# A change to a kernel

A Trainium2 kernel in Tile for eight cores. Each change is traced through the code before it is run; then its result is given, and at the end why.

## The inputs

From the reference program:

~~~python
kernel_name = 'mk_adaln_d1_jaxref_r4_345ef3'
~~~

The reference program's inputs, by name, type and shape, before any split over the cores:

~~~text
L0_attn_x: bfloat16 [16, 512, 256]
L0_attn_w_qkv: bfloat16 [256, 768]
L0_attn_w_proj: bfloat16 [256, 256]
L0_attn_b_proj: bfloat16 [256]
L0_ffn_router_weight: bfloat16 [16, 256]
L0_ffn_router_bias: bfloat16 [16]
L0_ffn_w_gate: bfloat16 [16, 128, 256]
L0_ffn_w_up: bfloat16 [16, 128, 256]
L0_ffn_w_down: bfloat16 [16, 256, 128]
L0_c: bfloat16 [16, 256]
L0_wmod: bfloat16 [256, 1536]
~~~

## The kernel

This version passes the check below.

~~~python
from contextlib import ExitStack
import numpy as np
import concourse.tile as tile
from concourse import mybir
F32 = mybir.dt.float32
BF = mybir.dt.bfloat16
ALU = mybir.AluOpType
AF = mybir.ActivationFunctionType
SHARD = ("core_a", "core_b", "hbm")
GROUPS = [list(range(8))]
NB, S, D, H, E = 2, 512, 256, 16, 16
def input_shard_spec():
    return {
        "L0_attn_x": (SHARD, None, None),
        "L0_c": (SHARD, None),
        "L0_ffn_w_gate": (SHARD, None, None),
        "L0_ffn_w_up": (SHARD, None, None),
        "L0_ffn_w_down": (SHARD, None, None),
    }
def _trig():
    inv = (1.0 / np.float32(10000.0) ** (np.arange(0, 16, 2, dtype=np.float32) / np.float32(16))).astype(np.float32)
    ang = (np.arange(S, dtype=np.float32)[None, :] * inv[:, None]).astype(np.float32)
    c, s = np.cos(ang), np.sin(ang)
    return np.tile(np.concatenate([c, c, s, s], 0), (4, 1)).astype(np.float32)
def _fold():
    r = np.arange(128)
    return ((r[:, None] // 32 == r[None, :] // 32) & (r[:, None] % 16 == r[None, :] % 16)).astype(np.float32)
CHUNKS = [(0, 0), (0, 1), (1, 0), (1, 1)]
def kernel(tc, ins, outs):
    nc = tc.nc
    V, G, A, T = nc.vector, nc.gpsimd, nc.scalar, nc.tensor
    x_in, c_in = ins["L0_attn_x"], ins["L0_c"]
    out = outs[0]
    out_v = out[:, :, :].rearrange("(r b) (c t p) f -> b c t p r f", b=2, c=2, t=2, p=128)
    npbf = mybir.dt.np(BF)
    trig_d = nc.inline_tensor(_trig(), name="trig_tab")
    fold_d = nc.inline_tensor(_fold().astype(npbf), name="fold_tab")
    id_d = nc.inline_tensor(np.eye(128, dtype=np.float32), name="ident_tab")
    idb_d = nc.inline_tensor(np.eye(128).astype(npbf), name="identb_tab")
    with ExitStack() as ctx:
        cst = ctx.enter_context(tc.tile_pool(name="cst", bufs=1))
        wrk = ctx.enter_context(tc.tile_pool(name="wrk", bufs=2))
        ppool = ctx.enter_context(tc.tile_pool(name="ppool", bufs=1))
        early = ExitStack()
        erl = early.enter_context(tc.tile_pool(name="erl", bufs=1))
        dram = ctx.enter_context(tc.tile_pool(name="dram", bufs=1, space=tile.bass.MemoryType.DRAM))
        ps = ctx.enter_context(tc.psum_pool(name="ps", bufs=1))
        xt = [cst.tile([128, 4, D], BF, name=f"xt{b}") for b in range(NB)]
        ct = cst.tile([128, 2, 2], BF, name="ct")
        idf = cst.tile([128, 128], F32, name="idf")
        wmod = erl.tile([128, 2, 1536], BF, name="wmod")
        wqkv = erl.tile([128, 2, 768], BF, name="wqkv")
        trig = erl.tile([128, S], F32, name="trig")
        fold = cst.tile([128, 128], BF, name="fold")
        wmod_v = ins["L0_wmod"][:, :].rearrange("(k p) n -> p k n", p=128)
        wqkv_v = ins["L0_attn_w_qkv"][:, :].rearrange("(k p) n -> p k n", p=128)
        x0_v = x_in[0].rearrange("(t p) f -> p t f", p=128)
        for b in range(NB):
            A.dma_start(out=ct[:, :, b], in_=c_in[b].rearrange("(k p) -> p k", p=128))
        for t2 in range(2):
            nc.sync.dma_start(out=xt[0][:, 2 * t2:2 * t2 + 2], in_=x0_v[:, 2 * t2:2 * t2 + 2])
        A.dma_start(out=wmod[:, :, 0:512], in_=wmod_v[:, :, 0:512])
        nc.sync.dma_start(out=wqkv[:, :, 0:512], in_=wqkv_v[:, :, 0:512])
        idb = cst.tile([128, 128], BF, name="idb")
        nc.sync.dma_start(out=idb[:], in_=idb_d[:, :])
        A.dma_start(out=trig[:], in_=trig_d[:, :])
        nc.sync.dma_start(out=fold[:], in_=fold_d[:, :])
        nc.sync.dma_start(out=idf[:], in_=id_d[:, :])
        nc.sync.dma_start(out=xt[1][:], in_=x_in[1].rearrange("(t p) f -> p t f", p=128))
        nc.sync.dma_start(out=wmod[:, :, 512:1536], in_=wmod_v[:, :, 512:1536])
        nc.sync.dma_start(out=wqkv[:, :, 512:768], in_=wqkv_v[:, :, 512:768])
        wg = erl.tile([128, 2, D], BF, name="wg")
        nc.sync.dma_start(out=wg[:], in_=ins["L0_ffn_w_gate"][:, :, :].rearrange("e i h -> i e h"))
        wu = erl.tile([128, 2, D], BF, name="wu")
        nc.sync.dma_start(out=wu[:], in_=ins["L0_ffn_w_up"][:, :, :].rearrange("e i h -> i e h"))
        wd = erl.tile([128, 2, 2, 128], BF, name="wd")
        for j in range(2):
            nc.sync.dma_start(out=wd[:, j], in_=ins["L0_ffn_w_down"][j].rearrange("(k p) i -> p k i", p=128))
        wproj = cst.tile([128, 2, D], BF, name="wproj")
        nc.sync.dma_start(out=wproj[:], in_=ins["L0_attn_w_proj"][:, :].rearrange("(k p) n -> p k n", p=128))
        bproj = cst.tile([128, D], BF, name="bproj")
        nc.sync.dma_start(out=bproj[:], in_=ins["L0_attn_b_proj"][:].partition_broadcast(128))
        rw = cst.tile([16, D], BF, name="rw")
        nc.sync.dma_start(out=rw[:], in_=ins["L0_ffn_router_weight"][:, :])
        rbias = cst.tile([128, E], BF, name="rbias")
        nc.sync.dma_start(out=rbias[:], in_=ins["L0_ffn_router_bias"][:].partition_broadcast(128))
        wmine = cst.tile([128, 2, 6, 128], BF, name="wmine")
        wall = cst.tile([128, 8, 2, 6, 128], BF, name="wall")
        wall_f = wall[:].rearrange("p r j q i -> p r (j q i)")
        ev = {(b, c): [cst.tile([128, 8, D if c else 2 * D], BF, name=f"ev{b}{c}{t}") if b == 1 else
                       dram.tile([8, 128, 2 * D], BF, name=f"ev{b}{c}{t}") for t in range(1 + (b and c))] for b, c in CHUNKS}
        okall = cst.tile([128, 8, 16], F32, name="okall")
        mainx = ExitStack()
        cc = mainx.enter_context(tc.collective(replica_groups=GROUPS, sems=7,
                                             shared_outs=[wall_f, okall[:]] + [t[:] for bc in CHUNKS for t in ev[bc]]))
        wz = erl.tile([128, 512], BF, name="wz")
        V.memset(wz[:], 0.0)
        wps = ps.tile([128, 512], F32, tag="b7", name="wps")
        for i in range(20):
            T.matmul(wps[:], lhsT=wz[:, 0:128], rhs=wz[:], start=True, stop=True)
        mhalf = cst.tile([128, 4], F32, name="mhalf")
        G.memset(mhalf[:], -0.5)
        onesf = cst.tile([128, 128], F32, name="onesf")
        G.memset(onesf[:], 1.0)
        s64 = cst.tile([128, 128], BF, name="s64")
        G.memset(s64[:], 1.0 / 64)
        modT = cst.tile([128, 12, 2], F32, name="modT")
        def layernorm_stats(src4, n, nm):
            st = wrk.tile([128, n, 6], F32, tag=f"st{n}", name=f"st_{nm}")
            mv = wrk.tile([128, n, 2], F32, tag=f"mv{n}", name=f"mv_{nm}")
            rs = wrk.tile([128, n], F32, tag=f"rs{n}", name=f"rs_{nm}")
            for t in range(n):
                V.bn_stats(st[:, t], src4[:, t])
                V.bn_aggr(mv[:, t], st[:, t])
            V.tensor_scalar(rs[:], mv[:, :, 1], 1e-5, None, ALU.add)
            G.tensor_tensor(rs[:], rs[:], mhalf[:, :n], ALU.pow)
            return mv, rs
        parts = cst.tile([128, 2, 3, 2], BF, name="parts")
        def silu_parts():
            th = cst.tile([128, 4], F32, name="th")
            sc = cst.tile([128, 2, 2], F32, name="sc")
            r1 = cst.tile([128, 2, 2], F32, name="r1")
            ctf = ct[:, :, :].rearrange("p k b -> p (k b)")
            A.activation(th[:], ctf, AF.Tanh, scale=0.5)
            rot = rotated_weights()
            next(rot)
            V.tensor_scalar(th[:], th[:], 0.5, 0.5, ALU.mult, ALU.add)
            next(rot)
            V.tensor_mul(sc[:].rearrange("p k b -> p (k b)"), th[:], ctf)
            next(rot)
            V.tensor_copy(parts[:, :, 0], sc[:])
            next(rot)
            V.tensor_sub(r1[:], sc[:], parts[:, :, 0])
            next(rot)
            V.tensor_copy(parts[:, :, 1], r1[:])
            next(rot)
            V.tensor_sub(parts[:, :, 2], r1[:], parts[:, :, 1])
        def modulation(kinds):
            k0, n = kinds[0], len(kinds)
            box = []
            def pe():
                mps = etile([128, 2 * n, 3, 2], F32, f"mps{k0}")
                box.append(mps)
                for i in range(2 * n):
                    col = k0 * 256 + i * 128
                    for k in range(2):
                        T.matmul(mps[:, i].rearrange("p a b -> p (a b)"), lhsT=wmod[:, k, col:col + 128],
                                 rhs=parts[:, k].rearrange("p a b -> p (a b)"), start=k == 0, stop=k == 1)
            def ev():
                V.tensor_reduce(modT[:, 2 * k0:2 * k0 + 2 * n], box[0][:].rearrange("p i a b -> p i b a"),
                                mybir.AxisListType.X, ALU.add)
                for i in (1, 4):
                    if i in kinds:
                        V.tensor_scalar(modT[:, 2 * i:2 * i + 2], modT[:, 2 * i:2 * i + 2], 1.0, None, ALU.add)
                for i in (2, 5):
                    if i in kinds:
                        g = modT[:, 2 * i:2 * i + 2]
                        mag, sgn = (wrk.tile([128, 2, 2], F32, tag=f"{n}", name=f"{n}{i}") for n in ("mag", "sgn"))
                        V.tensor_scalar(sgn[:], g, 0.0, 0.5, ALU.is_ge, ALU.subtract)
                        V.scalar_tensor_tensor(mag[:], g, -1.0, g, ALU.mult, ALU.max)
                        V.tensor_scalar(mag[:], mag[:], 0.25, 2.0, ALU.max, ALU.mult)
                        V.tensor_mul(g, mag[:], sgn[:])
            return [(pe, ev)]
        wqk = erl.tile([128, 2, 32, 32], BF, name="wqk")
        wv4 = wqkv[:, :, 0:512].rearrange("p k (h d) -> p k h d", d=16)
        hT, QT, KT, VV = [], [], [], []
        etag, enum = [0], ["b4", "b5", "b6", "b7"]
        def etile(shape, dt, name):
            etag[0] = (etag[0] + 1) % len(enum)
            return ps.tile(shape, dt, tag=enum[etag[0]], name=name)
        def rotated_weights():
            for k in range(2):
                yield V.tensor_copy(wqk[:, k, :, 0:16], wv4[:, k])
                yield V.tensor_scalar(wqk[:, k, :, 16:24], wv4[:, k, :, 8:16], -1.0, None, ALU.mult)
                yield V.tensor_copy(wqk[:, k, :, 24:32], wv4[:, k, :, 0:8])
        def normed(b, mv, rs):
            hn = erl.tile([128, 4, D], BF, tag="hn", name=f"hn{b}")
            for t in range(4):
                V.tensor_scalar(hn[:, t], xt[b][:, t], mv[:, t, 0:1], rs[:, t:t + 1], ALU.subtract, ALU.mult)
            return hn
        def project_h(b, hn):
            ht = erl.tile([128, 2, S], BF, name=f"hT{b}")
            hT.append(ht)
            QT.append(cst.tile([128, 4, S], BF, name=f"QT{b}"))
            KT.append(cst.tile([128, 4, S], BF, name=f"KT{b}"))
            def unit(f):
                box = []
                def pe():
                    pt = etile([128, 4, 128], BF, f"pt{b}{f}")
                    box.append(pt)
                    for t in range(4):
                        T.transpose(pt[:, t], hn[:, t, f * 128:(f + 1) * 128], idb[:])
                def ev():
                    pt = box[0]
                    dst = ht[:, f].rearrange("p (t q) -> p t q", t=4)
                    if f == 0:
                        A.activation(dst, pt[:], AF.Identity, scale=modT[:, 2 + f, b:b + 1], bias=modT[:, f, b:b + 1])
                    else:
                        V.tensor_scalar(dst, pt[:], modT[:, 2 + f, b:b + 1], modT[:, f, b:b + 1], ALU.mult, ALU.add)
                return pe, ev
            return [unit(0), unit(1)]
        def project_qk(b):
            ht = hT[b]
            def proj(g, qk):
                box = []
                def pe():
                    p1 = etile([128, S], F32, f"pq{b}{g}{qk}")
                    box.append(p1)
                    hh = qk * 16 + g * 4
                    for k in range(2):
                        T.matmul(p1[:], lhsT=wqk[:, k, hh:hh + 4, :].rearrange("p h d -> p (h d)"),
                                 rhs=ht[:, k], start=k == 0, stop=k == 1)
                def ev():
                    if qk == 1:
                        V.tensor_mul(KT[b][:, g], box[0][:], trig[:])
                    else:
                        aq[g] = erl.tile([128, S], BF, tag="aq", name=f"aq{b}{g}", bufs=2)
                        V.tensor_mul(aq[g][:], box[0][:], trig[:])
                return pe, ev
            def fold_unit(g):
                box = []
                def pe():
                    p2 = etile([128, S], F32, f"pf{b}{g}")
                    box.append(p2)
                    T.matmul(p2[:], lhsT=fold[:], rhs=aq[g][:], start=True, stop=True)
                def ev():
                    A.copy(QT[b][:, g], box[0][:])
                return pe, ev
            aq = {}
            u = [proj(0, 0), proj(0, 1)]
            for g in range(4):
                if g < 3:
                    u += [proj(g + 1, 0)]
                u += [fold_unit(g)]
                if g < 3:
                    u += [proj(g + 1, 1)]
            return u
        def project_v(b):
            ht = hT[b]
            vt = cst.tile([128, 4, H, 17], BF, name=f"V{b}")
            G.memset(vt[:, :, :, 16:17], 1.0)
            VV.append(vt)
            def unit(t2):
                box = []
                def pe():
                    p1 = etile([128, 2, D], F32, f"pv{b}{t2}")
                    box.append(p1)
                    for t in range(2):
                        q0 = (t2 * 2 + t) * 128
                        for k in range(2):
                            T.matmul(p1[:, t], lhsT=ht[:, k, q0:q0 + 128], rhs=wqkv[:, k, 512:768],
                                     start=k == 0, stop=k == 1)
                def ev():
                    V.tensor_copy(vt[:, t2 * 2:t2 * 2 + 2, :, 0:16], box[0][:].rearrange("p t (h d) -> p t h d", d=16))
                return pe, ev
            return [unit(0), unit(1)]
        gaw, gbb, bgs = [], [], []
        x1 = [cst.tile([128, 4, D], F32, name=f"x1_{b}") for b in range(NB)]
        def gates(b):
            box, dgs = [], []
            def pre():
                for i, kind in enumerate((2, 5)):
                    for f in range(2):
                        dg = wrk.tile([128, 128], F32, tag="dg", name=f"dg{b}{i}{f}", bufs=4)
                        V.tensor_scalar(dg[:], idf[:], modT[:, 2 * kind + f, b:b + 1], None, ALU.mult)
                        dgs.append(dg)
            def pe():
                gp = etile([128, 2, D], F32, f"gp{b}")
                box.append(gp)
                for i in range(2):
                    for f in range(2):
                        T.matmul(gp[:, i, f * 128:(f + 1) * 128], lhsT=onesf[:], rhs=dgs[2 * i + f][:], start=True, stop=True)
            def ev():
                g2 = cst.tile([128, 2, D], F32, name=f"gate{b}")
                A.copy(g2[:], box[0][:])
                box.append(g2)
                gbb.append(g2)
            def ev2():
                g2 = box[1]
                wp = cst.tile([128, 2, D], BF, name=f"wp{b}")
                for k in range(2):
                    V.tensor_mul(wp[:, k], wproj[:, k], g2[:, 0])
                bg = wrk.tile([128, D], F32, tag="bg", name=f"bg{b}")
                V.tensor_mul(bg[:], bproj[:], g2[:, 0])
                bgc = cst.tile([128, D], BF, name=f"bgc{b}")
                G.tensor_copy(bgc[:], bg[:])
                G.tensor_sub(bg[64:128], bg[64:128], bgc[64:128])
                G.tensor_copy(bgc[64:128], bg[64:128])
                bgs.append(bgc)
                gaw.append(wp)
            return [(None, pre), (pe, ev), (None, ev2)]
        def weights():
            def unit(j, part):
                box = []
                def pe():
                    p1 = etile([128, 3, 128], BF, f"pw{j}{part}")
                    box.append(p1)
                    for n in range(3):
                        q = part * 3 + n
                        src = (wg[:, j, (q % 2) * 128:(q % 2 + 1) * 128] if q < 2 else
                               wu[:, j, (q % 2) * 128:(q % 2 + 1) * 128] if q < 4 else wd[:, j, q % 2])
                        T.transpose(p1[:, n], src, idb[:])
                def ev():
                    V.tensor_copy(wmine[:, j, part * 3:part * 3 + 3], box[0][:])
                return pe, ev
            def send():
                inc = cc.remote_dma_broadcast_einops(wall_f, wmine[:].rearrange("p j q i -> p (j q i)"),
                                                     remote_sem=cc.sems[0], repeat="R p f -> S p R f")
                cc.wait_inc(cc.sems[0], inc, acquire=[wall_f])
            return [unit(j, part) for j in range(2) for part in range(2)] + [(None, send)]
        rwT = cst.tile([128, 2, E], F32, name="rwT")
        rbias_f = cst.tile([128, E], F32, name="rbias_f")
        gs8 = cst.tile([128, 2, 8], F32, name="gs8")
        G.memset(gs8[:], -1e30)
        def router_weights():
            box = []
            def pe():
                p1 = etile([128, 2, E], BF, "prw")
                box.append(p1)
                for f in range(2):
                    T.transpose(p1[:, f], rw[:, f * 128:(f + 1) * 128], idb[0:16, 0:16])
            def ev():
                V.tensor_copy(rwT[:], box[0][:])
                V.tensor_copy(rbias_f[:], rbias[:])
            return [(pe, ev)]
        h2b, cbc, cb_dma, sgs, P, where = {}, {}, {}, {}, {}, {}
        recs = cst.tile([128, 8, H], F32, name="recs")
        flag = cst.tile([1, 1], mybir.dt.int32, name="flag")
        def check():
            rf = recs[:].rearrange("p t h -> p (t h)")
            cl = wrk.tile([128, 128], F32, tag="dg", name="chk_cl", bufs=4)
            okm = cst.tile([128, 1], F32, name="okm")
            V.tensor_scalar(cl[:], rf, 1e-15, 1e15, ALU.max, ALU.min)
            V.tensor_tensor(cl[:], cl[:], rf, ALU.is_equal)
            V.tensor_reduce(okm[:], cl[:], mybir.AxisListType.X, ALU.min)
            yield
            cp = ps.tile([128, 1], F32, tag="b4", name="chk_ps")
            T.matmul(cp[:], lhsT=onesf[:], rhs=okm[:], start=True, stop=True)
            yield
            okc = cst.tile([128, 16], F32, name="okc")
            V.tensor_copy(okc[:], cp[:].to_broadcast([128, 16]))
            yield
            inc = cc.remote_dma_broadcast_einops(okall[:], okc[:], remote_sem=cc.sems[6], repeat="R p f -> S p R f")
            cc.wait_inc(cc.sems[6], inc, acquire=[okall[:]])
            yield
        def settle():
            low = cst.tile([1, 1], F32, name="low")
            V.tensor_reduce(low[:], okall[0:1].rearrange("p r f -> p (r f)"), mybir.AxisListType.X, ALU.min)
            V.tensor_scalar(flag[:], low[:], 127.5, None, ALU.is_lt)
        def exact_probabilities(b, c):
            for g in range(4):
                for hp in range(2):
                    for n, bu in enumerate(bursts_of(c)):
                        used = bu[-1][3] + bu[-1][2]
                        P[b, c, 2 * g + hp, n] = ppool.tile([128, 2, used], BF, tag=f"P{c}", bufs=8 if c == 0 else 16,
                                                            name=f"Px{b}{c}{g}{hp}{n}")
                    for i in range(2):
                        r = 64 * hp + 32 * i
                        for tt in range(2):
                            qt = 2 * c + tt
                            w = (qt + 1) * 128
                            s = gu_tile("w0", [128, 512], F32)
                            T.matmul(s[:, :w], lhsT=QT[b][r:r + 32, g, qt * 128:w], rhs=KT[b][r:r + 32, g, :w],
                                     start=True, stop=True)
                            sf = mw.tile([128, 512], F32, tag="tn", name=f"sx{nc.get_next_instruction_name()}")
                            V.tensor_copy(sf[:, :w], s[:, :w])
                            G.affine_select(sf[:, w - 128:w], sf[:, w - 128:w], [[-1, 128]], ALU.is_ge, -1e30,
                                            base=0, channel_multiplier=1)
                            mxr = wrk.tile([128, 1], F32, tag="mxr", name=f"mx{nc.get_next_instruction_name()}")
                            V.tensor_reduce(mxr[:], sf[:, :w], mybir.AxisListType.X, ALU.max)
                            V.tensor_scalar(mxr[:], mxr[:], -0.25, None, ALU.mult)
                            pe = mw.tile([128, 512], BF, tag="a2", name=f"pe{nc.get_next_instruction_name()}", bufs=3)
                            A.activation(pe[:, :w], sf[:, :w], AF.Exp, scale=0.25, bias=mxr[:])
                            tp = gu_tile("w1", [128, 4, 128], BF)
                            for kt in range(qt + 1):
                                T.transpose(tp[:, kt], pe[:, kt * 128:(kt + 1) * 128], idb[:])
                                n, q0, off = where[c, kt]
                                d = off + qt * 128 - q0
                                V.tensor_copy(P[b, c, 2 * g + hp, n][:, i, d:d + 128], tp[:, kt])
        def gu_tile(tag, shape, dt):
            return pW.tile(shape, dt, tag=tag, name=f"x{nc.get_next_instruction_name()}")
        def bursts_of(c):
            if c == 0:
                return [[(0, 0, 256, 0), (1, 128, 128, 256)]]
            return [[(0, 256, 256, 0), (1, 256, 256, 256)], [(2, 256, 256, 0), (3, 384, 128, 256)]]
        for c in range(2):
            for n, bu in enumerate(bursts_of(c)):
                for kt, q0, nq, off in bu:
                    where[c, kt] = (n, q0, off)
        sturn = [0]
        def burst(b, c, g, hp, n, tag=None):
            bu = bursts_of(c)[n]
            used = bu[-1][3] + bu[-1][2]
            sturn[0] ^= 1
            s = pS.tile([128, 2, 512], F32, tag=tag or f"s{sturn[0]}", name=f"s{b}{c}{g}{hp}{n}")
            for kt, q0, nq, off in bu:
                for i in range(2):
                    r = 64 * hp + 32 * i
                    T.matmul(s[:, i, off:off + nq], lhsT=KT[b][r:r + 32, g, kt * 128:(kt + 1) * 128],
                             rhs=QT[b][r:r + 32, g, q0:q0 + nq], start=True, stop=True)
            def rest():
                p = ppool.tile([128, 2, used], BF, tag=f"P{c}", name=f"P{b}{c}{g}{hp}{n}", bufs=8 if c == 0 else 16)
                A.activation(p[:], s[:, :, :used], AF.Exp, scale=0.25)
                for kt, q0, nq, off in bu:
                    if kt >= 2 * c:
                        d = off + kt * 128 - q0
                        G.affine_select(p[:, :, d:d + 128], p[:, :, d:d + 128], [[0, 2], [1, 128]],
                                        ALU.is_ge, 0.0, base=0, channel_multiplier=-1)
                P[b, c, 2 * g + hp, n] = p
            return rest
        def bursts(b, c, tags):
            todo = [(g, hp, n) for g in range(4) for hp in range(2) for n in range(c + 1)]
            if len(tags) == 1:
                for k, t in enumerate(todo):
                    rest = burst(b, c, *t, tags[0])
                    yield
                    rest()
                    yield
                return
            rest = burst(b, c, *todo[0], tags[0])
            for k in range(len(todo)):
                after = burst(b, c, *todo[k + 1], tags[(k + 1) % 2]) if k + 1 < len(todo) else None
                yield
                rest()
                rest = after
                yield
        shared = {}
        def chain(b, c, tt, mt=None):
            if (b, c) not in shared:
                shared[b, c] = (wrk.tile([128, 2, 256], F32, tag="h2f", name=f"h2f{b}{c}"),
                                wrk.tile([128, 2, 256], BF, tag="h2b", name=f"h2b{b}{c}", bufs=4),
                                wrk.tile([128, 2, E], F32, tag="r_sg", name=f"r_sg{b}{c}"))
            hf, hb, sg = shared[b, c]
            h2b[b, c], sgs[b, c] = hb, sg
            qt = 2 * c + tt
            mt = mt or f"b{4 + tt}"
            pv = ps.tile([128, H, 17], F32, tag=mt, name=f"pv{b}{qt}")
            done = 0
            for h in range(H):
                g, i = divmod(h, 2)
                for kt in range(qt + 1):
                    n, q0, off = where[c, kt]
                    d = off + qt * 128 - q0
                    T.matmul(pv[:, h], lhsT=P[b, c, g, n][:, i, d:d + 128], rhs=VV[b][:, kt, h],
                             start=kt == 0, stop=kt == qt)
                done += qt + 1
                if done >= 10:
                    done = 0
                    yield
            yield
            rec = recs[:, 4 * b + qt]
            V.reciprocal(rec, pv[:, :, 16])
            o = wrk.tile([128, H, 16], BF, tag="o", name=f"o{b}{qt}")
            V.tensor_mul(o[:], pv[:, :, 0:16], rec.unsqueeze(2).to_broadcast([128, H, 16]))
            yield
            ot_ps = ps.tile([128, 2, 128], BF, tag=mt, name=f"otp{b}{qt}")
            of = o[:].rearrange("p h d -> p (h d)")
            for f in range(2):
                T.transpose(ot_ps[:, f], of[:, f * 128:(f + 1) * 128], idb[:])
            yield
            ot = wrk.tile([128, 2, 128], BF, tag="ot", name=f"ot{b}{qt}")
            V.tensor_copy(ot[:], ot_ps[:])
            yield
            pj = ps.tile([128, 1, D], F32, tag=mt, name=f"pj{b}{qt}")
            T.matmul(pj[:, 0], lhsT=idb[:], rhs=xt[b][:, qt], start=True, stop=False)
            T.matmul(pj[:, 0], lhsT=s64[:], rhs=bgs[b][:], start=False, stop=False)
            for f in range(2):
                T.matmul(pj[:, 0], lhsT=ot[:, f], rhs=gaw[b][:, f], start=False, stop=f == 1)
            yield
            nm = f"f{b}{qt}"
            st = wrk.tile([128, 1, 6], F32, tag="st1", name=f"st_{nm}")
            mv = wrk.tile([128, 2], F32, tag="mv1", name=f"mv_{nm}")
            rs = wrk.tile([128, 1], F32, tag="rs1", name=f"rs_{nm}")
            V.bn_stats(st[:, 0], pj[:, 0])
            V.bn_aggr(mv[:], st[:, 0])
            V.tensor_scalar(rs[:], mv[:, 1:2], 1e-5, None, ALU.add)
            yield
            G.tensor_tensor(rs[:], rs[:], mhalf[:, :1], ALU.pow)
            V.tensor_copy(x1[b][:, qt], pj[:, 0])
            yield
            h2n = wrk.tile([128, D], F32, tag="h2n", name=f"h2n{b}{qt}")
            V.tensor_scalar(h2n[:], pj[:, 0], mv[:, 0:1], rs[:, 0:1], ALU.subtract, ALU.mult)
            yield
            hp = ps.tile([128, 2, 128], F32, tag=mt, name=f"hp{b}{qt}")
            for f in range(2):
                T.transpose(hp[:, f], h2n[:, f * 128:(f + 1) * 128], idf[:])
            yield
            A.activation(hf[:, 0, tt * 128:(tt + 1) * 128], hp[:, 0], AF.Identity,
                         scale=modT[:, 8, b:b + 1], bias=modT[:, 6, b:b + 1])
            V.tensor_scalar(hf[:, 1, tt * 128:(tt + 1) * 128], hp[:, 1], modT[:, 9, b:b + 1], modT[:, 7, b:b + 1],
                            ALU.mult, ALU.add)
            yield
            lp = ps.tile([128, E], F32, tag=mt, name=f"lp{b}{qt}")
            for f in range(2):
                T.matmul(lp[:], lhsT=hf[:, f, tt * 128:(tt + 1) * 128], rhs=rwT[:, f], start=f == 0, stop=f == 1)
            G.tensor_copy(hb[:, :, tt * 128:(tt + 1) * 128], hf[:, :, tt * 128:(tt + 1) * 128])
            yield
            A.activation(sg[:, tt], lp[:], AF.Tanh, scale=0.5)
            yield
        def router(b, c):
            sg = sgs[b, c]
            def small(shape, nm, dt=F32):
                return wrk.tile(shape, dt, tag=f"r_{nm}", name=f"r_{nm}{b}{c}")
            V.tensor_scalar(sg[:], sg[:], 0.5, 0.5, ALU.mult, ALU.add)
            ss = small([128, 8, 4], "ss")
            V.tensor_add(ss[:].rearrange("p (t g) d -> p t (g d)", t=2), sg[:],
                         rbias_f[:].unsqueeze(1).to_broadcast([128, 2, E]))
            mx, s3 = small([128, 8, 2], "mx"), small([128, 8, 3], "s3")
            V.tensor_tensor(mx[:], ss[:, :, 0:2], ss[:, :, 2:4], ALU.max)
            V.tensor_add(s3[:, :, 0:2], ss[:, :, 0:2], ss[:, :, 2:4])
            V.tensor_add(s3[:, :, 2:3], mx[:, :, 0:1], mx[:, :, 1:2])
            yield
            V.tensor_reduce(gs8[:, :, 0:4], s3[:].rearrange("p (t g) d -> p t g d", t=2), mybir.AxisListType.X, ALU.max)
            g8, t8 = small([128, 2, 8], "g8"), small([128, 2, 8], "t8")
            pen, mk = small([128, 2, 4], "pen"), small([128, 2, E], "mk")
            wr, wsum = small([128, 2, E], "wr"), small([128, 2], "ws")
            for tt in range(2):
                V.max(g8[:, tt], gs8[:, tt])
            for tt in range(2):
                V.tensor_scalar(pen[:, tt], gs8[:, tt, 0:4], g8[:, tt, 1:2], -1e9, ALU.is_lt, ALU.mult)
            yield
            V.tensor_add(mk[:].rearrange("p t (g d) -> p (t g) d", d=4), ss[:],
                         pen[:].rearrange("p t g -> p (t g)").unsqueeze(2).to_broadcast([128, 8, 4]))
            for tt in range(2):
                V.max(t8[:, tt], mk[:, tt])
            for tt in range(2):
                V.scalar_tensor_tensor(wr[:, tt], mk[:, tt], t8[:, tt, 3:4], sg[:, tt], ALU.is_ge, ALU.mult,
                                       accum_out=wsum[:, tt:tt + 1])
            yield
            V.tensor_scalar(wsum[:], wsum[:], 1e-20, None, ALU.add)
            V.reciprocal(wsum[:], wsum[:])
            wb = small([128, 2, E], "wb", BF)
            for tt in range(2):
                V.tensor_scalar(wb[:, tt], wr[:, tt], wsum[:, tt:tt + 1], 2.5, ALU.mult, ALU.mult)
            cd = dram.tile([16, 256], BF, name=f"cd{b}{c}")
            for tt in range(2):
                nc.sync.dma_start(out=cd[:, tt * 128:(tt + 1) * 128].rearrange("e p -> p e"), in_=wb[:, tt])
            cb = mw.tile([128, E, 256], BF, tag="cb", name=f"cb{b}{c}", bufs=3)
            nc.sync.dma_start(out=cb[:].rearrange("p e q -> p (e q)"),
                              in_=cd[:].rearrange("e q -> (e q)").partition_broadcast(128))
            cbc[b, c] = cb
            yield
        cx = [cc]
        class Piece:
            def __init__(self, b, c, tiles, acc_tag):
                self.b, self.c, self.tiles, self.acc_tag = b, c, tiles, acc_tag
                self.q0, self.w = tiles[0] * 128, len(tiles) * 128
                self.nm = f"{b}{c}{tiles[0]}"
        class Group:
            def __init__(self, p, e, n, last=False):
                self.p, self.e, self.n, self.last, self.twice = p, e, n, last, False
            def m1(self, gp, up):
                self.half(0, gp)
                self.half(1, up)
            def half(self, q, dst):
                p, e, n, w = self.p, self.e, self.n, self.p.w
                if q:
                    self.up = dst
                else:
                    self.gp = dst
                if True:
                    for j in range(n):
                        for k in range(2):
                            T.matmul(dst[:, j * w:(j + 1) * w], lhsT=wall[:, (e + j) // 2, (e + j) % 2, q * 2 + k],
                                     rhs=h2b[p.b, p.c][:, k, p.q0:p.q0 + w], start=k == 0, stop=k == 1)
            def silu(self):
                self.m, self.id, self.a1 = self.n * self.p.w, f"{self.p.nm}{self.e}", None
                self.a1 = mw.tile([128, 512], BF, tag="si", name=f"si{self.id}", bufs=2)
                A.activation(self.a1[:, :self.m], self.gp, AF.Silu)
            def tanh(self):
                self.m, self.id, self.a1 = self.n * self.p.w, f"{self.p.nm}{self.e}", None
                self.tn = mw.tile([128, 512], F32, tag="tn", name=f"tn{self.id}")
                A.activation(self.tn[:, :self.m], self.gp, AF.Tanh, scale=0.5)
            def gate(self):
                self.gate1()
                self.gate2()
            def gate1(self):
                m = self.m
                if self.a1 is not None:
                    return
                self.twice = True
                self.a1 = mw.tile([128, 512], F32, tag="a1", name=f"a1{self.id}")
                V.scalar_tensor_tensor(self.a1[:, :m], self.tn[:, :m], 1.0, self.gp, ALU.add, ALU.mult)
            def gate2(self):
                m = self.m
                self.a2 = mw.tile([128, 512], BF, tag="a2", name=f"a2{self.id}", bufs=3)
                if self.twice:
                    V.scalar_tensor_tensor(self.a2[:, :m], self.a1[:, :m], 0.5, self.up, ALU.mult, ALU.mult)
                else:
                    V.tensor_mul(self.a2[:, :m], self.a1[:, :m], self.up)
            def route(self):
                p, m = self.p, self.m
                self.a3 = mw.tile([128, 512], BF, tag="a3", name=f"a3{self.id}", bufs=5)
                (V if self.last else G).tensor_mul(
                    self.a3[:, :m].rearrange("p (e q) -> p e q", q=p.w), self.a2[:, :m].rearrange("p (e q) -> p e q", q=p.w),
                    cbc[p.b, p.c][:, self.e:self.e + self.n, p.q0:p.q0 + p.w])
            def m3(self):
                p, e = self.p, self.e
                if e == 0:
                    p.acc = ps.tile([128, len(p.tiles), D], F32, tag=p.acc_tag, name=f"acc{p.nm}{nc.get_next_instruction_name()}")
                for j in range(self.n):
                    for i in range(len(p.tiles)):
                        T.matmul(p.acc[:, i], lhsT=self.a3[:, j * p.w + i * 128:j * p.w + (i + 1) * 128],
                                 rhs=wall[:, (e + j) // 2, (e + j) % 2, 4:6].rearrange("p a i -> p (a i)"),
                                 start=(e == 0 and j == 0 and i == 0), stop=(e + j == E - 1), skip_group_check=True)
                return e + self.n == E
        def result(p):
            nt, b, c = len(p.tiles), p.b, p.c
            yt = wrk.tile([128, nt, D], F32, tag=f"yt{nt}", name=f"yt{p.nm}", bufs=1)
            V.tensor_mul(yt[:], p.acc[:], gbb[b][:, 1:2].to_broadcast([128, nt, D]))
            p.mo = wrk.tile([128, nt, D], BF, tag=f"mo{nt}", name=f"mo{p.nm}", bufs=3 if nt == 2 else 2)
            t0 = 2 * c + p.tiles[0]
            V.tensor_add(p.mo[:], yt[:], x1[b][:, t0:t0 + nt])
        def send(p):
            nt, b, c = len(p.tiles), p.b, p.c
            piece = p.tiles[0] if nt == 1 else 0
            d, sem = ev[b, c][piece], cx[0].sems[1 + CHUNKS.index((b, c)) + piece]
            inc = cx[0].remote_dma_broadcast_einops(d[:], p.mo[:].rearrange("p t f -> p (t f)"), remote_sem=sem,
                                                    repeat="R p f -> S p R f" if b == 1 else "R p f -> S R p f")
            cx[0].wait_inc(sem, inc, acquire=[d[:]])
            for i, tt in enumerate(p.tiles):
                src = d[:, :, i * D:(i + 1) * D]
                nc.sync.dma_start(out=out_v[b, c, tt], in_=src if b == 1 else src.rearrange("r p f -> p r f"))
        def groups_of(p):
            n = 512 // p.w
            return [Group(p, e, n) for e in range(0, E, n)]
        def every(*gens):
            for g in gens:
                yield from g
        def units(todo):
            back = None
            for pe, evac in todo:
                if back:
                    back()
                if pe:
                    pe()
                back = evac
                yield
            back()
            yield
        def hold(gen):
            while mw is None:
                yield
            yield from gen
        active, mw = [], None
        def spawn(gen, delay=0, first=False):
            active.insert(0 if first else len(active), [delay, gen])
        def beats(n=None):
            while active and (n is None or n > 0):
                for it in list(active):
                    if it[0] > 0:
                        it[0] -= 1
                    else:
                        try:
                            next(it[1])
                        except StopIteration:
                            active.remove(it)
                if n is not None:
                    n -= 1
        with tc.manual_schedule(engines={mybir.EngineType.DVE}):
            st0 = layernorm_stats(xt[0], 4, "a0")
            silu_parts()
            hn0 = normed(0, *st0)
            for pe, evac in modulation([0, 1]) + project_h(0, hn0):
                pe()
                evac()
            st1 = layernorm_stats(xt[1], 4, "a1")
        psS = ExitStack()
        pS = psS.enter_context(tc.psum_pool(name="pS", bufs=1))
        def now(todo):
            for pe, evac in todo:
                if pe:
                    pe()
                evac()
        def drain(gen):
            for _ in gen:
                pass
        def scores(b, c, g):
            for hp in range(2):
                for n in range(c + 1):
                    burst(b, c, g, hp, n)()
        def project_and_score(b, c):
            u = project_qk(b)
            for g, order in enumerate(((0, 3, 1), (2, 6, 4), (5, 9, 7), (8, 11, 10))):
                now([u[i] for i in order])
                scores(0, c, g)
        project_and_score(0, 0)
        now(project_v(0) + modulation([2, 3, 4, 5]) + gates(0) + weights() + router_weights())
        enum[:] = ["b6", "b7"]
        now(project_h(1, normed(1, *st1)))
        project_and_score(1, 1)
        now(project_v(1) + gates(1))
        early.close()
        mw = ctx.enter_context(tc.tile_pool(name="mw", bufs=2, reuse_waits="tile"))
        with tc.high_priority(offset=110):
            for t in range(2):
                drain(chain(0, 0, t))
            drain(router(0, 0))
        for g in range(4):
            scores(1, 0, g)
        for t in range(2):
            drain(chain(0, 1, t))
        drain(router(0, 1))
        for g in range(4):
            scores(1, 1, g)
        pieces = [Piece(0, 0, [0, 1], "b7"), Piece(0, 1, [0, 1], "b6"), Piece(1, 0, [0, 1], "b7"),
                  Piece(1, 1, [0], "b6"), Piece(1, 1, [1], "b7")]
        todo = [g for p in pieces for g in groups_of(p)]
        for g in todo[-2:]:
            g.last = True
        inflight, closing, last = [], [], []
        def finish_pieces():
            if closing:
                p = closing.pop(0)
                result(p)
                send(p)
        def close(g):
            if g.m3():
                closing.append(g.p)
        psS.close()
        pW = ctx.enter_context(tc.psum_pool(name="pW", bufs=1, reuse_waits="tile"))
        turn, count = [0], [0]
        def gu(w, wide):
            count[0] += 1
            turn[0] = (turn[0] + 1) % (3 if wide else 2)
            pool, tag = ((pW, "w0"), (pW, "w2"), (ps, "b4"))[turn[0]]
            g, u = (pool.tile([128, 512], F32, tag=f"{tag[0]}{int(tag[1]) + i}", name=f"gu{count[0]}{i}") for i in range(2))
            return g[:], u[:]
        ET = mybir.EngineType
        manual = ExitStack()
        manual.enter_context(tc.manual_schedule(engines={ET.PE, ET.Activation, ET.DVE, ET.Pool}))
        spawn(every(chain(1, 0, 0), chain(1, 1, 0)))
        spawn(every(chain(1, 0, 1), router(1, 0), chain(1, 1, 1), router(1, 1), check()), 2)
        while todo:
            wide = not active
            if len(todo) == 5:
                settle()
            beats(1)
            g = todo.pop(0)
            gp, up = gu(g.p.w, wide)
            h = last.pop() if last else None
            g.half(0, gp)
            if h:
                h.gate1()
            beats(1)
            g.half(1, up)
            g.silu()
            if h:
                h.gate2()
                h.route()
                inflight.append(h)
            last.append(g)
            finish_pieces()
            while len(inflight) > 2:
                close(inflight.pop(0))
        h = last.pop()
        h.gate()
        h.route()
        for g in inflight + [h]:
            close(g)
            finish_pieces()
        manual.close()
        mainx.close()
        unsafe = nc.values_load(flag[0:1, 0:1], min_val=0, max_val=1)
        with tc.If(unsafe != 0):
            with tc.collective(replica_groups=GROUPS, sems=6, shared_outs=[t[:] for bc in CHUNKS for t in ev[bc]]) as again:
                cx[0] = again
                for b, c in CHUNKS:
                    exact_probabilities(b, c)
                    shared.pop((b, c))
                    for tt in range(2):
                        for _ in chain(b, c, tt):
                            pass
                    for _ in router(b, c):
                        pass
                    for piece in ([[0], [1]] if b and c else [[0, 1]]):
                        p = Piece(b, c, piece, "b6")
                        for g in groups_of(p):
                            g.m1(*gu(p.w, False))
                            g.silu()
                            g.gate()
                            g.route()
                            g.m3()
                        result(p)
                        send(p)
~~~

## The check

Each version is built for the chip and then run in the instruction-level simulator with its race detector on. The run must end, and the outputs must be finite and agree with the reference within bounds. A version can fail by a data race, a semaphore race, a deadlock, NaN or inf, wrong values, a read of memory that it has not written, or a refusal by the build. The simulator fills memory that was never written with NaN and refuses most reads of bytes that still belong to an earlier tile. Tile gives a tile its slot at its first write; tiles of one tag take their slots in the order in which the code first writes them, while other ready work may be reordered; a deadlock over slots is found when the kernel is built.

## Change 1, to the kernel above

~~~diff
--- before.py
+++ after.py
@@ -703,6 +703,9 @@
         drain(router(0, 1))
         for g in range(4):
             scores(1, 1, g)
+        for t in range(2):
+            drain(chain(1, 0, t))
+        drain(router(1, 0))
         pieces = [Piece(0, 0, [0, 1], "b7"), Piece(0, 1, [0, 1], "b6"), Piece(1, 0, [0, 1], "b7"),
                   Piece(1, 1, [0], "b6"), Piece(1, 1, [1], "b7")]
         todo = [g for p in pieces for g in groups_of(p)]
@@ -729,8 +732,8 @@
         ET = mybir.EngineType
         manual = ExitStack()
         manual.enter_context(tc.manual_schedule(engines={ET.PE, ET.Activation, ET.DVE, ET.Pool}))
-        spawn(every(chain(1, 0, 0), chain(1, 1, 0)))
-        spawn(every(chain(1, 0, 1), router(1, 0), chain(1, 1, 1), router(1, 1), check()), 2)
+        spawn(chain(1, 1, 0), 6)
+        spawn(every(chain(1, 1, 1), router(1, 1), check()), 2)
         while todo:
             wide = not active
             if len(todo) == 5:
~~~

### Trace

1. Hunks in order.
   - Hunk 1, after `scores(1, 1, g)`: adds `drain(chain(1, 0, t))` for t = 0, 1 and `drain(router(1, 0))`. It touches, among others, PSUM tags b4/b5, wrk tags (`h2f`, `h2b`, `r_sg`, `r_*`), recs columns 4 and 5, x1[1], a DRAM `cd10` and one `cb` slot.
   - Hunk 2: the two spawned generators lose the (1,0) work. `chain(1, 1, 0)` now has delay 6. The other generator, `chain(1, 1, 1), router(1, 1), check()`, keeps delay 2.

2. Hunk 1, operands. `chain(1,0,t)` reads P[1,0,...] from `scores(1, 0, g)`, VV[1] from `project_v(1)`, and gaw[1] and bgs[1] from `gates(1)`. All are emitted earlier under those names. `router(1,0)` needs `mw`, which opens before the first drain. Both chains are drained before that router, so both halves of sg(1,0) are written first. This closes.

3. Hunk 1, slots. `cb` has bufs=3: (0,0), (0,1) and (1,0) take three free slots, and only (1,1) needs a recycled one, that of (0,0). `r_sg` has bufs=2: (1,0) follows (0,0), whose reader `router(0, 0)` is already emitted. `h2f` behaves the same way, and `h2b` has bufs=4. No reader of a recycled tile is still to come, so no slot cycle shows here. Pool sizes do not grow.

4. Hunk 2, beat arithmetic. `spawn` stores `[delay, gen]`, and `beats` decrements until zero before calling `next`. With delay 6, the k-th `next` falls at beat 6+k; with delay 2, at beat 2+k. The loop runs two beats per group.

5. `chain(1,1,0)`: qt = 2, `done += qt + 1` adds 3 per head, and `if done >= 10` fires at h = 3, 7, 11, 15, giving 4 yields. The bare `yield` is the fifth. Then the segments are: 6 rec/o, 7 otp, 8 ot, 9 pj, 10 stats, 11 pow/x1, 12 h2n, 13 hp, 14 hf, 15 lp/hb, 16 `A.activation(sg[:, tt], lp[:], AF.Tanh, scale=0.5)`. So sg[:, 0] is written at beat 22.

6. `chain(1,1,1)`: qt = 3, 4 per head, yields at h = 2, 5, 8, 11, 14, then the bare yield as sixth. Rec is segment 7, and tanh is segment 17. So sg[:, 1] is written at beat 19. `next` number 18 leaves the chain and enters `router(1, 1)` in the same call, at beat 20.

7. Question: does `router(1,1)` read a half of sg that has no writer yet? Its first line is `V.tensor_scalar(sg[:], sg[:], 0.5, 0.5, ALU.mult, ALU.add)`, over all of [128, 2, 16]. At beat 20 only half 1 has been written; half 0 comes at beat 22. The read precedes the write in program order by two beats, so no read-after-write dependency can be formed. The later tanh is instead ordered after this read. So nothing printed moves the tanh ahead.

8. What the bytes hold: the sg(1,1) tile takes its slot at its first write, at beat 19, in tag `r_sg` with two buffers. Its slot was last used by (0,1), the fourth tile following the second. Half 0 therefore still carries that earlier tile's data, and no write of sg(1,1) has covered it. The suspicion holds: this is a read of another tile's bytes.

9. Comparison with the earlier schedule: `chain(1,0,0)` had 3 + 1 + 11 = 15 yields, so tanh of (1,1,0) came at beat 15 + 16 = 31. The router began at 2 + 15 + 4 + 17 + 1 = 39. The removed (1,0) work gave that margin; delay 6 against 2, with chains of 16 and 17, reverses it.

10. `check()`: its first segment is `next` 22, beat 24. `recs` for (1,1,0) is written at beat 12, so that read closes.

11. `cb` for (1,1): router segment 4 is `next` 21, beat 23, iteration 12. The last route of piece (0,0) is emitted in iteration 9, so slot reuse closes. `settle()` at five groups left comes far later than `check()`. `wide` uses b4/b5 only when `active` is empty, after both chains.

12. Forecast: hunk 1 holds. The spawn delays let `router(1, 1)` read sg[:, 0] at beat 20, before its write at beat 22, on every run. The simulator should refuse that read as bytes of an earlier tile. Wrong routing values would be the later symptom only if that read were let through.

Verdict before the run: it reads memory that it has not written, or goes out of bounds (chance of passing: 3 in 100).

### Result

The version read memory that it had not written, or went out of bounds.

~~~text
concourse.bass_interp.WorkerFailure: Worker process crashed during simulation: 2 (exit code 1), 4 (exit code 1), 5 (exit code 1), 6 (exit code 1), 7 (exit code 1), 8 (exit code 1)
Worker 2 raised RuntimeError: Attempt to read data for sbuf tensor r_sg11_1475 (id: 218) accessed memory that's potentially conflicting with
- r_sg01_959 (line 432, id: 149)
(The other workers' errors are in this exception's `raised`, and on stderr.)
~~~

## Trying a fix

Steps 7 and 8 found it: worker 2's message names r_sg11_1475 as the tile read and r_sg01_959 (id 149) as the earlier owner of its slot. Delay 6 on chain(1, 1, 0) set it off; a repair must emit that chain's tanh before router(1, 1).

~~~diff
--- before.py
+++ after.py
@@ -733,5 +733,5 @@
         manual = ExitStack()
         manual.enter_context(tc.manual_schedule(engines={ET.PE, ET.Activation, ET.DVE, ET.Pool}))
-        spawn(chain(1, 1, 0), 6)
+        spawn(chain(1, 1, 0))
         spawn(every(chain(1, 1, 1), router(1, 1), check()), 2)
         while todo:
~~~

Without the delay, the tanh of half 0 falls at beat 16 and that of half 1 at 19, so the router at beat 20 reads two written halves. The tags b4 and b5 keep the chains apart, and no pool grows. The router's cb tile is still written in iteration 12, after the last route of piece (0,0) in iteration 9. A later fault that this one hid, in the moved (1,0) work or in settle(), remains possible but is unlikely. Chance of passing: 90 in 100.

The patched version passed the check.

The run confirms that, with half 0's tanh written before the router's first read, the refusal is gone and no other fault appears; the patched version was not run on a chip. The patch cures the fault by putting the write earlier in the code, and keeps the moved (1,0) work. It gives up the delay of 6. A larger delay on the second `spawn` is another place to mend.

## Why change 1 failed

The rule that decides the case is the stated check: most reads of bytes that still belong to an earlier tile are refused, the router's `V.tensor_scalar` read of `sg` among them. A dependency of the router on a tanh can only be formed when the tanh comes first in the code.

In the kernel before the change the order held by the beats: tanh of half 0 at beat 29, router at beat 39.

A chip would be harmed too, by the code (not run): `ss` would be formed from another tile's values in half 0. The late tanh would also leave that half unscaled for `wr`.

The trace in hindsight. The forecast before the first run was right. Steps 5 to 8 decided it, and their beats hold when recounted.

Step 9 is false: "had 3 + 1 + 11 = 15 yields". At qt = 0 `done` gains 1 per head and reaches 10 once, at h = 9, so `chain(1, 0, 0)` has 1 + 1 + 11 = 13. Hence "beat 15 + 16 = 31" should be 13 + 16 = 29. The step's 39 for the router is right, so the old margin was 10 beats. Its "The removed (1,0) work gave that margin" is also too strong: that work gave 6 of the 10 beats, and delays 0 and 2 alone leave 4, as in the patched version.

The pass supports the closings in steps 2 and 3. Steps 10 and 11 recount correctly. In the patched version `recs` for (1,1,0) is written at beat 6 instead of 12, and the beats of `check()` and of `cb` for (1,1) do not move, so both orders still hold.

To carry over. When generators advanced in lockstep are regrouped or given new delays, count for each the beat of every write that a joint consumer reads, and confirm that each of the consumer's reads comes after the writes of the bytes that it reads.
